# A change to a kernel

A Trainium2 kernel in raw Bass. Each change is traced through the code before it is run; then its result is given, and at the end why.

## The inputs

From the reference program:

~~~python
kernel_name = 'mk_prb_d1_jaxref_r4_2c641e'
~~~

The reference program's inputs, by name, type and shape:

~~~text
L0_attn_x: float32 [4, 2048, 256]
L0_attn_Wq: float32 [256, 256]
L0_attn_bq: float32 [256]
L0_attn_Wk: float32 [256, 256]
L0_attn_bk: float32 [256]
L0_attn_Wv: float32 [256, 256]
L0_attn_bv: float32 [256]
L0_ffn_g1: float32 [256]
L0_ffn_Wq: float32 [256, 256]
L0_ffn_Wdkv: float32 [256, 128]
L0_ffn_Wuk: float32 [128, 256]
L0_ffn_Wuv: float32 [128, 256]
L0_ffn_Wo: float32 [256, 256]
L0_ffn_g2: float32 [256]
L0_ffn_gate_w: float32 [256, 8]
L0_ffn_w1: float32 [8, 256, 512]
L0_ffn_w2: float32 [8, 512, 256]
~~~

## The kernel

This version passes the check below. Parts that the changes do not touch are left out, as marked.

~~~python
from contextlib import ExitStack
import concourse.bass as bass
from concourse import mybir
F32 = mybir.dt.float32
BF16 = mybir.dt.bfloat16
U32 = mybir.dt.uint32
ALU = mybir.AluOpType
ACT = mybir.ActivationFunctionType
AX_X = mybir.AxisListType.X
P = 128
B, S, D = 4, 2048, 256
T = B * S
H, DH = 16, 16
L = 128
E, F = 8, 512
KD = D // P
CT = 512
TT = CT // P
NC = S // CT
HG = 4
NG = H // HG
VW = 32
# ... lines 23 to 25 left out
Q_PART = (0, 0, 1, 1, 0, 2)
K_PART = (0, 1, 0, 1, 2, 0)
PAIR = HG // 2
HALF = 4 * DH
# ... lines 30 to 32 left out
SUMS = DH + 1
HEAD_PIECES = [(i, pc, min(CT, (i + 1) * P - pc * CT)) for i in range(KT) for pc in range(i // TT + 1)]
def together(width):
    return PAIR if PAIR * width <= CT else 1
PAIRS = [(h, together(width), (i, pc, width)) for i, pc, width in HEAD_PIECES for h in range(0, PAIR, together(width))]
N_PAIR = len(PAIRS)
N_LOAD = 16 * (4 * len(Q_PART) + 2)
N_STORE_O = 16 * HG
SUMS_LANDED = 16 * HG
# ... lines 42 to 44 left out
DIVIDED = RAW_LANDED + 1
QUOTIENT_STORED = DIVIDED + 16
SHARED = {}
HEAD_BLOCKS = 2 * B * NG
UNITS = HEAD_BLOCKS // 2
def wait_apart(eng, sem, value, apart):
    eng.wait_ge(sem, value)
    eng.sem_inc(apart, 1)
# ... lines 53 to 64 stand in the diff
    row, slots = half * HALF + g % 4 * DH, slice(g // 4 * PAIR, (g // 4 + 1) * PAIR)
    tile, part = ((q6, Q_PART), (k6, K_PART))[of]
    sp.dma_start(tile[row:row + DH, slots, :], qk_heads[of, part[g], heads, :, :].rearrange("h d t -> d h t")).then_inc(loaded, 16)
def store_neg(sp, q6, neg_hi, neg_lo, stored):
    for half in range(2):
        for r, part in enumerate((neg_hi, neg_lo)):
            row = half * HALF + NEG + r
            sp.dma_start(q6[row:row + 1, PAIR:HG, :].rearrange("a h (i p) -> a (h i) p", p=P),
                         part[half * PAIR * KT:(half + 1) * PAIR * KT, :]).then_inc(stored, 16)
def set_ones(eng, k6, ones, stored):
    for half in range(2):
        row = half * HALF + NEG
        for slot in range(PAIR, HG):
            eng.dma_start(k6[row:row + 2, slot, :].rearrange("r (c t) -> r c t", c=NC),
                          ones[0:2, :].unsqueeze(1).to_broadcast([2, NC, CT])).then_inc(stored, 16)
def gather_sums(eng, sums, sums_of, n, steps):
    for hh in range(HG):
        eng.dma_start(sums[hh * VW:(hh + 1) * VW, :], sums_of[n, hh, DH, :].rearrange("(q j) -> q j", q=VW)).then_inc(steps, 16)
# ... lines 83 to 93 left out
    nc.gpsimd.affine_select(out=mask_q[:, :, :], in_=mask_q[:, :, :], compare_op=ALU.is_ge, fill=-BIG,
                            base=HALF, pattern=[[-HALF, 3], [1, P]], channel_multiplier=-1)
    return nc.gpsimd.affine_select(out=mask_k[:, :, :], in_=mask_k[:, :, :], compare_op=ALU.is_ge, fill=-BIG,
                                   base=-HALF, pattern=[[HALF, 3], [-1, P]], channel_multiplier=1)
# ... lines 98 to 101 left out
def score_halves(nc, banks, q6, k6, h, heads, piece, ident_b, mask_q):
    i, pc, width = piece
    diagonal = pc == i // TT
    last = [None, None]
    for k in range(heads):
        for half in range(2):
# ... lines 108 to 117 left out
def phase1_project(nc, apart, x_v, w, xn_v, qk_parts, v_dram, head_qkv, qk_heads, v_units, units):
    q6, k6, _ = units[0]
    with ExitStack() as ctx:
# ... lines 121 to 135 stand in the diff
        wuv = sb("p1_wuv", [P, D])
        g1 = sb("p1_g1", [P, KD])
        half = sb("p1_minus_half", [P, TT])
# ... lines 139 to 141 left out
        heads = sb("p1_heads", [P, 2, TT, 3, D])
# ... lines 143 to 145 left out
        xn = sb("p1_xn", [P, 2, TT, D])
# ... lines 147 to 157 left out
        vx = sb("p1_vx", [P, 2, TT, H, VW])
# ... lines 159 to 167 left out
        w_loaded = sem("p1_w_loaded")
        consts = sem("p1_consts")
# ... lines 170 to 181 left out
        hT_done = sem("p1_hT_done")
# ... lines 183 to 189 stand in the diff
        part2_done = sem("p1_part2_done")
        c_done = sem("p1_c_done")
# ... lines 192 to 200 stand in the diff
        maxima_steps = sem("p1_maxima_steps")
        next_loaded = sem("p1_next_loaded")
        maxima_stored = sem("p1_maxima_stored")
        block = ctx.enter_context(nc.Block())
        QUIET = B // 2
        def chunks(eng, body):
# ... lines 207 to 212 left out
        SPOTS = 12
        WITH_PAIRS = NC * (B - QUIET) - 1
        def pairs_beside(n, spot):
# ... lines 216 to 218 left out
            first, end = j * N_PAIR // WITH_PAIRS, (j + 1) * N_PAIR // WITH_PAIRS
            return range(first + spot * (end - first) // SPOTS, first + (spot + 1) * (end - first) // SPOTS)
        def uses(b, c):
            return (NC // 2) * b + c // 2
        @block.sync
        def _(sp):
# ... lines 225 to 232 left out
            for i, name in enumerate(("q", "k", "v")):
                sp.dma_start(wh[:, :, i, :], w[f"attn_W{name}"].rearrange("(k p) n -> p k n", p=P)).then_inc(w_loaded, 16)
                sp.dma_start(bh[:, i, :], w[f"attn_b{name}"].partition_broadcast(P)).then_inc(w_loaded, 16)
            def store_xn(b, c, n):
                wait_apart(sp, xn_done, n + 1, apart)
                sp.dma_start(xn_v[b, c], xn[:, c % 2, :, :]).then_inc(xn_stored[c % 2], 16)
            def load_x(b, c):
                sp.dma_start(x[:, c % 2, :, :], x_v[b, c]).then_inc(x_loaded[c % 2], 16)
            def store_parts(b, c, n, j):
                wait_apart(sp, part2_done, 4 * n + j + 1, apart)
                sp.dma_start(qk_parts[j // 2, :, b, (j % 2) * P:(j % 2 + 1) * P, c * CT:(c + 1) * CT]
                             .rearrange("a p t -> p a t"), parts[:, c % 2, j, :, :]).then_inc(parts_stored[c % 2], 16)
            store_xn(0, 0, 0)
            load_x(0, 2)
            LOAD_SPOTS = 4
            def load_beside(n, spot):
                at = LOAD_SPOTS * (n - NC) + spot
# ... lines 250 to 268 stand in the diff
                load_beside(n, 0)
# ... lines 270 to 281 left out
                if not follows:
                    wait_apart(sp, maxima_steps, 4, apart)
                    store_neg(sp, q6, neg_hi, neg_lo, maxima_stored)
# ... lines 285 to 302 stand in the diff
        @block.gpsimd
        def _(pool):
            nc.gpsimd.memset(ident_b[:, :], 0.0)
            nc.gpsimd.memset(ident[:, :], 0.0).then_inc(consts, 1)
            nc.gpsimd.memset(half[:, :], -0.5)
            nc.gpsimd.memset(plus_half[:, :], 0.5).then_inc(consts, 1)
            nc.gpsimd.memset(vx[:, :, :, :, :], 0.0).then_inc(consts, 1)
            wait_apart(pool, consts, 3, apart)
            nc.gpsimd.affine_select(out=ident_b[:, :], in_=ident_b[:, :], compare_op=ALU.not_equal, fill=1.0,
                                    base=0, pattern=[[-1, P]], channel_multiplier=1)
            nc.gpsimd.affine_select(out=ident[:, :], in_=ident[:, :], compare_op=ALU.not_equal, fill=1.0,
                                    base=0, pattern=[[-1, P]], channel_multiplier=1).then_inc(consts, 1)
            nc.gpsimd.memset(vx[:, :, :, :, DH:DH + 1], 1.0).then_inc(consts, 1)
# ... lines 316 to 320 left out
            def inverse_rms(n, s):
                wait_apart(pool, ss_done, n + 1, apart)
                nc.gpsimd.tensor_scalar(meansq[:, :], ss[:, :], 1.0 / D, EPS_RMS, ALU.mult, ALU.add).then_inc(mean_done, 1)
                wait_apart(pool, mean_done, n + 1, apart)
                nc.gpsimd.tensor_tensor(rrms[:, :], meansq[:, :], half[:, :], ALU.pow).then_inc(rrms_done, 1)
                nc.gpsimd.tensor_tensor(rms[:, s, :], meansq[:, :], plus_half[:, :], ALU.pow).then_inc(rms_done, 1)
# ... lines 327 to 454 left out
        def _(act):
# ... lines 456 to 468 left out
            act.wait_ge(consts, 5)
# ... lines 470 to 472 left out
            def body(b, c, n, follows):
# ... lines 474 to 479 left out
                act.wait_ge(v_done, 2 * n)
# ... lines 481 to 487 stand in the diff
                        copy_hT(n + 1, (c + 1) % 2, i)
                    act.wait_ge(v_done, 2 * n + i + 1)
                    nc.scalar.copy(vx[:, s, 2 * i:2 * i + 2, :, 0:DH],
# ... lines 491 to 493 left out
        def _(pe):
# ... lines 495 to 578 left out
def phase2_attend(nc, apart, qk_heads, v_units, o, head_qkv, attn_rows, first_units):
    SHARED["o"] = o
    sums_of = SHARED["sums"] = nc.dram_tensor("o_with_sums", [UNITS, HG, SUMS, S], F32, kind="Internal").ap()
    inverse_of = SHARED["inverse"] = nc.dram_tensor("o_inverse_sums", [UNITS, HG, S], F32, kind="Internal").ap()
    assert UNITS == B * NG
    STEPS = [(c, kt) for c in range(NC) for kt in range(TT * (c + 1))]
    N_STEP = len(STEPS)
    LAST = [max(i for i, (c, _) in enumerate(STEPS) if c == cc) for cc in range(NC)]
# ... lines 587 to 614 stand in the diff
        assert len(slots) == SLOTS
        q6, k6, vg = zip(*slots)
        probs = sb("p2_probs", [P, 2 * (LAG + 1), 2, CT])
        piece_max = sb("p2_piece_max", [P, 2, HG, KT, NC])
# ... lines 619 to 622 left out
        sums = sb("p2_sums", [P, HG * S // P])
        inverse = sb("p2_inverse", [P, HG * S // P])
        raw = sb("p2_raw", [P, S // 2])
        spread = sb("p2_spread", [P, S // 2])
        head_in = sb("p2_head_in", [P, 2, 3, H, DH])
# ... lines 628 to 634 left out
        head_o = sb("p2_head_o", [P, 2, H, DH])
# ... lines 636 to 638 left out
        consts = sem("p2_consts")
        loaded = [sem(f"p2_loaded{s}") for s in range(SLOTS)]
# ... lines 641 to 647 left out
# ... lines 648 to 654 stand in the diff
        head_scored = sem("p2_head_scored")
        head_max_done = sem("p2_head_max_done")
# ... lines 657 to 667 stand in the diff
        def pair_item(p):
            return 2 * p + sum(at <= p for at in TURNED_AT)
        def turn_item(u):
            return 2 * TURNED_AT[u - 1] + u - 1
        def units(body):
# ... lines 673 to 675 left out
        def _(sp):
# ... lines 677 to 679 left out
            def store_o(n, c):
                wait_apart(sp, pv_copied, NC * n + c + 1, apart)
                for hh in range(HG):
                    sp.dma_start(sums_of[n, hh, :, c * CT:(c + 1) * CT],
                                 pv_sb[hh * VW:hh * VW + SUMS, c % 2, :]).then_inc(o_stored[c % 2], 16)
            def load_sums(n):
                for slot in range(2):
                    wait_apart(sp, o_stored[slot], N_STORE_O * (1 + NC // 2 * (n + 1)), apart)
# ... lines 688 to 693 left out
            def load_values(n):
                wait_apart(sp, inverse_steps, INVERSE_STORED * (n + 1), apart)
                if n:
                    wait_apart(sp, quotient_steps, QUOTIENT_STORED * n, apart)
                load_raw(sp, raw, spread, sums_of, inverse_of, n, quotient_steps)
# ... lines 699 to 707 stand in the diff
                for i in range(N_STEP):
# ... lines 709 to 722 stand in the diff
                        store_values(n - 2)
                    if n and i == 15:
# ... lines 725 to 735 stand in the diff
            nc.gpsimd.memset(neg_max[:, :], 0.0)
            nc.gpsimd.memset(minus_one[:, :], -1.0).then_inc(consts, 1)
            wait_apart(pool, consts, 1, apart)
            pool.sem_inc(head_steps, 1)
# ... lines 740 to 748 stand in the diff
            def score_heads(m, u, loads, before):
                wait_apart(pool, head_loaded[u], 16 * loads, apart)
                step(nc.gpsimd.tensor_tensor(
                    terms[:, :, :, :], head_in[:, u, 0, :, :].unsqueeze(2).to_broadcast([P, H, H, DH]),
                    head_in[:, u, 1, :, :].unsqueeze(1).to_broadcast([P, H, H, DH]), ALU.mult), before + 1)
                width = DH // 2
# ... lines 755 to 766 left out
            def weigh_heads(m, u, stores, before):
# ... lines 768 to 772 left out
                width = H // 2
# ... lines 774 to 777 left out
                src, width = head_p[:, u, :, :], H // 2
                for k in range(4):
                    step(nc.gpsimd.tensor_tensor(head_sum[:, :, 0:width], src[:, :, 0:width],
                                                 src[:, :, width:2 * width], ALU.add), before + 5 + k)
                    src, width = head_sum[:, :, :], width // 2
                step(nc.gpsimd.tensor_tensor(head_inv[:, :], head_sum[:, :, 0], minus_one[:, :], ALU.pow), before + 9)
                wait_apart(pool, head_stored[u], 16 * stores, apart)
# ... lines 785 to 796 stand in the diff
                wait_apart(pool, quotient_steps, QUOTIENT_STORED * n + RAW_LANDED, apart)
                nc.gpsimd.tensor_tensor(raw[:, :], raw[:, :], spread[:, :], ALU.mult).then_inc(quotient_steps, 1)
            def body(n):
                for u in range(2):
# ... lines 801 to 807 stand in the diff
            with pool.Fori(1, UNITS - 1) as n:
                body(n)
                divide(n - 1)
            for u in range(2):
                shift_heads(2 * (UNITS - 1) + u, u)
# ... lines 813 to 820 stand in the diff
            for done in (neg_max_done, neg_hi_done):
                dve.sem_inc(done, 1)
            dve.sem_inc(head_done, 2)
            dve.wait_ge(consts, 1)
# ... lines 825 to 832 left out
            def reduce_maxima(n):
                dve.wait_ge(ring_free, RING + pair_item(N_PAIR * n - 1) + 2)
# ... lines 835 to 899 left out
        def _(pe):
# ... lines 901 to 936 left out
            def values(n, s, i):
                c, kt = STEPS[i]
# ... lines 939 to 941 left out
                pe.wait_ge(probs_done, 2 + 2 * (N_STEP * n + i) + 2)
# ... lines 943 to 947 left out
            def maxima(first, end):
                for p in range(first, end):
                    score_pair(p)
                    if p + 1 in TURNED_AT:
# ... lines 952 to 965 stand in the diff
# ... lines 966 to 968 left out
# ... lines 969 to 991 stand in the diff
        spread = sb("p3_spread", [P, S // 2])
        x2 = sb("p3_x2", [P, TT, D])
# ... lines 994 to 996 left out
        res = sb("p3_res", [P, 2, TT, D])
# ... lines 998 to 1009 left out
        base = sb("p3_base", [P, E])
# ... lines 1011 to 1020 left out
        count = sb("p3_count", [P, E])
        count_i = sb("p3_count_i", [P, E], mybir.dt.int32)
        tiles = sb("p3_tiles", [P, E])
        ends = sb("p3_ends", [P, E])
# ... lines 1025 to 1030 left out
        mla_ps = [bank(f"p3_mla{i}_ps") for i in range(2)]
        tT_ps = [bank(f"p3_tT{k}_ps") for k in range(KD)]
        small_ps = bank("p3_small_ps")
        logit_bank = bank("p3_logit_ps")
# ... lines 1035 to 1044 stand in the diff
        x2_done = sem("p3_x2_done")
        ss_done = sem("p3_ss_done")
        rms_steps = sem("p3_rms_steps")
        res_done = sem("p3_res_done")
# ... lines 1049 to 1070 left out
        def chunks(eng, body):
# ... lines 1072 to 1078 left out
        def uses(b, c):
            return (NC // 2) * b + c // 2
# ... lines 1081 to 1096 stand in the diff
            load_raw(sp, raw, spread, sums_of, inverse_of, UNITS - 1, last_quotient)
# ... lines 1098 to 1103 stand in the diff
            store_res(0, 0)
            def body(b, c, n, ahead):
                if ahead >= NC:
                    wait_apart(sp, res_done, n + 1, apart)
                    load(b + 1, c)
                if ahead >= 1:
                    wait_apart(sp, res_done, n + 2, apart)
# ... lines 1111 to 1114 left out
            wait_apart(sp, consts, 1, apart)
# ... lines 1116 to 1129 left out
                wait_apart(sp, place_stored[s], 16 * ALL // 2, apart)
# ... lines 1131 to 1137 stand in the diff
            exact = dict(allow_small_or_imprecise_dtypes=True)
            nc.gpsimd.iota(iota_e[:, :], [[1, E]], base=0, channel_multiplier=0, **exact)
# ... lines 1140 to 1147 stand in the diff
                wait_apart(pool, ss_done, n + 1, apart)
# ... lines 1149 to 1158 stand in the diff
                wait_apart(pool, pos_done, n + 1, apart)
# ... lines 1160 to 1165 left out
            for c in range(NC):
                wait_apart(pool, scattered[c], 16 * 2 * TT * B, apart)
        @block.vector
        def _(dve):
# ... lines 1170 to 1177 stand in the diff
                dve.wait_ge(loaded[c], N_LOADED * (b + 1))
                dve.wait_ge(res_done, n)
                dve.wait_ge(th_done, n)
# ... lines 1181 to 1187 stand in the diff
                for t in range(TT):
                    last = nc.vector.scalar_tensor_tensor(th[:, c, t, :], x2[:, t, :], rrms[:, t:t + 1], g2[:, :],
                                                          ALU.mult, ALU.mult)
                last.then_inc(th_done, 1)
            def add_x(b, c, n):
# ... lines 1193 to 1203 stand in the diff
                def link(ins):
# ... lines 1205 to 1278 left out
        def _(act):
# ... lines 1280 to 1299 left out
                    squares(n + 2)
# ... lines 1301 to 1307 stand in the diff
                for i in range(2):
# ... lines 1309 to 1315 stand in the diff
                pe.wait_ge(th_done, n + 1)
# ... lines 1317 to 1329 left out
            def ranks(n):
                pe.wait_ge(either_done, n + 1)
                pe.wait_ge(place_done, n)
                for t in range(TT):
                    nc.tensor.matmul(rank_ps[:, t, :], before[:, :], either[:, t, :], start=True, stop=t == 0)
                    for t0 in range(t):
                        nc.tensor.matmul(rank_ps[:, t, :], ones[:, :], either[:, t0, :], start=False, stop=t0 == t - 1)
# ... lines 1337 to 1346 stand in the diff
                if ahead >= 2:
# ... lines 1348 to 1350 left out
                ranks(n)
# ... lines 1352 to 1357 stand in the diff
    HH = H * H
    with ExitStack() as ctx:
# ... lines 1360 to 1366 stand in the diff
        rows = sb("p4_rows", [P, 2, RT, D])
# ... lines 1368 to 1381 left out
        hid_ps = [bank(f"p4_hid{i}_ps") for i in range(2)]
# ... lines 1383 to 1389 stand in the diff
        rT_copied = sem("p4_rT_copied")
# ... lines 1391 to 1416 left out
        def _(sp):
# ... lines 1418 to 1426 left out
            def body(g, has_blocks, first, last):
                for i in range(4):
# ... lines 1429 to 1437 left out
                    sp.dma_start(w2[:, u, :, :], w["ffn_w2"][bass.ds(e, 1), :, :].rearrange("a (k p) f -> p (a k) f", p=P)
                                 ).then_inc(w1_loaded[u], 16)
                    if has_blocks and i % 2 and not first:
                        load_block(2 * g + i // 2, i // 2)
# ... lines 1442 to 1451 stand in the diff
                nc.gpsimd.tensor_tensor(
# ... lines 1453 to 1517 left out
        def _(act):
# ... lines 1519 to 1561 left out
            for u in range(2):
# ... lines 1563 to 1569 stand in the diff
                for k in range(KD):
# ... lines 1571 to 1585 left out
            def second(n, u):
# ... lines 1587 to 1595 left out
            def body(g, has_blocks, first, last):
                for i in range(4):
# ... lines 1598 to 1600 left out
                        transpose_rows(n + 1, 1 - u, 2 * g + (i + 1) // 2)
# ... lines 1602 to 1608 stand in the diff
# ... lines 1609 to 1613 left out
        loaded = [sem(f"p5_loaded{i}") for i in range(NC)]
# ... lines 1615 to 1618 left out
        stored = [sem(f"p5_stored{i}") for i in range(NC)]
        block = ctx.enter_context(nc.Block())
        def chunks(eng, body):
# ... lines 1622 to 1625 left out
        def _(sp):
# ... lines 1627 to 1673 left out
def build(nc, w, out):
    dram = lambda name, shape, dt=F32: nc.dram_tensor(name, shape, dt, kind="Internal").ap()
    xn = dram("xn", [T, D])
# ... lines 1677 to 1679 left out
    res = dram("res", [T, D])
# ... lines 1681 to 1686 left out
    heads = dram("head_qkv", [T, 3 * D])
# ... lines 1688 to 1691 left out
    o_v = o.rearrange("(b k g) d (c t) -> b c (g d) k t", b=B, k=KD, c=NC)
    qk_heads = qk.rearrange("a p b (h d) t -> a p (b h) d t", d=DH)
    with ExitStack() as all_phases:
        apart = all_phases.enter_context(nc.semaphore("apart"))
# ... lines 1696 to 1722 left out
~~~

## The check

Each version is built for the chip and then run in the instruction-level simulator with its race detector on. The run must end, and the outputs must be finite and agree with the reference within bounds. A version can fail by a data race, a semaphore race, a deadlock, NaN or inf, wrong values, a read of memory that it has not written, or a refusal by the build. The simulator fills memory that was never written with NaN and refuses most reads of bytes that still belong to an earlier tile. The race detector takes semaphore waits and drains, with what follows from them, as order. Queue order serves between TensorE's matmuls and transposes, except in the row-tile case below; on another engine it does not order a compute instruction's write after an earlier compute instruction's read, whatever the distance. It also counts as data races, when nothing orders them, two engines on one PSUM bank and 32-partition quadrant, reads included; two matmuls from different row tiles of one tiling mode into one bank and quadrant; and two Pool instructions in which different Q7 cores both read or both write the same 16 partitions, the cores being counted from each operand's start partition. A wait on an engine's compute instruction covers its earlier compute instructions. Most reads of SBUF or PSUM bytes last written under another tensor's name are refused, padding included.

## Change 1, to the kernel above

~~~diff
--- before.py
+++ after.py
@@ -53,12 +53,15 @@
 def half_rows(half, second):
     return slice(half * HALF, half * HALF + PASS_ROWS[second])
 N_PART = 4 * len(Q_PART) + 2
-def load_part(sp, qk_heads, v_units, n, i, q6, k6, vg, loaded):
+def rows_of(v_units):
+    return v_units.rearrange("u t v -> (u t v)").rearrange("(b t x) -> b t x", b=B, t=S)
+def load_part(sp, qk_heads, v_rows, n, i, q6, k6, vg, loaded):
     if i >= N_PART - 2:
         i -= N_PART - 2
-        half = slice(i * S // 2, (i + 1) * S // 2)
+        half, group = slice(i * S // 2, (i + 1) * S // 2), n % NG
         sp.dma_start(vg[:, i * KT // 2:(i + 1) * KT // 2, :],
-                     v_units[bass.ds(n, 1), half, :].rearrange("a (k p) v -> p (a k) v", p=P)).then_inc(loaded, 16)
+                     v_rows[n // NG, half, group * HG * VW:(group + 1) * HG * VW].rearrange("(k p) v -> p k v", p=P)
+                     ).then_inc(loaded, 16)
         return
     half, g, of = i // 2 // len(Q_PART), i // 2 % len(Q_PART), i % 2
     heads = bass.ds(n * HG + half * PAIR, PAIR)
@@ -121,15 +124,17 @@
         sb = lambda name, shape, dt=F32: ctx.enter_context(nc.sbuf_tensor(name, shape, dt))
         sem = lambda name: ctx.enter_context(nc.semaphore(name))
         bank = lambda name: ctx.enter_context(nc.psum_tensor(name, [P, CT], F32))
-        shared = ExitStack()
-        keep = lambda name, shape, dt=F32: shared.enter_context(nc.sbuf_tensor(name, shape, dt))
+        shared = SHARED["stack"] = ExitStack()
+        keep = lambda name, shape, dt=F32: shared.enter_context(nc.sbuf_tensor(name, shape, dt, side="right"))
+        keep_sem = lambda name: shared.enter_context(nc.semaphore(name))
+        v_rows = rows_of(v_units)
         ident = keep("ident", [P, P])
         ident_b = keep("ident_b", [P, P], BF16)
         mask_q = keep("mask_q", [P, 3, P], BF16)
         mask_k = keep("mask_k", [P, 3, P], BF16)
         ones = keep("ones", [2, CT], BF16)
-        SHARED["until_attended"] = shared
         SHARED["consts"] = (ident, ident_b, mask_q, mask_k, ones)
+        SHARED["chunks"] = (x_v, xn_v, w)
         wq = sb("p1_wq", [P, KD, D])
         wdkv = sb("p1_wdkv", [P, KD, L])
         wuk = sb("p1_wuk", [P, D])
@@ -183,7 +188,7 @@
         qk_done = sem("p1_qk_done")
         heads_done = sem("p1_heads_done")
         heads_taken = sem("p1_heads_taken")
-        heads_stored = [sem(f"p1_heads_stored{s}") for s in range(2)]
+        heads_stored = [keep_sem(f"p1_heads_stored{s}") for s in range(2)]
         part0_done = sem("p1_part0_done")
         rest_done = sem("p1_rest_done")
         part1_done = sem("p1_part1_done")
@@ -192,9 +197,10 @@
         cT_done = sem("p1_cT_done")
         v_done = sem("p1_v_done")
         vx_done = sem("p1_vx_done")
-        xn_stored = [sem(f"p1_xn_stored{s}") for s in range(2)]
-        parts_stored = [sem(f"p1_parts_stored{s}") for s in range(2)]
-        vx_stored = [sem(f"p1_vx_stored{s}") for s in range(2)]
+        xn_stored = [keep_sem(f"p1_xn_stored{s}") for s in range(2)]
+        parts_stored = [keep_sem(f"p1_parts_stored{s}") for s in range(2)]
+        vx_stored = [keep_sem(f"p1_vx_stored{s}") for s in range(2)]
+        SHARED["stored"] = (xn_stored, parts_stored, vx_stored, heads_stored)
         unit_loaded = sem("p1_unit_loaded")
         row_scored = sem("p1_row_scored")
         row_free = sem("p1_row_free")
@@ -250,19 +256,17 @@
                 if at == 1:
                     for s in range(2):
                         wait_apart(sp, parts_stored[s], 16 * 4 * NC // 2, apart)
-                        wait_apart(sp, vx_stored[s], 16 * NG * NC // 2, apart)
+                        wait_apart(sp, vx_stored[s], 16 * NC // 2, apart)
+                        wait_apart(sp, heads_stored[s], 16 * NC // 2, apart)
                 first = LOAD_SPOTS * NC - 1
                 if 1 <= at <= first:
                     for i in range((at - 1) * N_PART // first, at * N_PART // first):
-                        load_part(sp, qk_heads, v_units, 0, i, *units[0], unit_loaded)
+                        load_part(sp, qk_heads, v_rows, 0, i, *units[0], unit_loaded)
                 at -= LOAD_SPOTS * NC
-                second = LOAD_SPOTS * NC * (B - 2) - 2
+                second = LOAD_SPOTS * NC * (B - 2) - 4
                 if 0 <= at < second:
                     for i in range(at * N_PART // second, (at + 1) * N_PART // second):
-                        load_part(sp, qk_heads, v_units, 1, i, *units[1], next_loaded)
-                if at == second:
-                    for _, k6_u, _ in units:
-                        set_ones(sp, k6_u, ones, next_loaded)
+                        load_part(sp, qk_heads, v_rows, 1, i, *units[1], next_loaded)
             def body(b, c, n, follows):
                 s = c % 2
                 store_parts(b, c, n, 0)
@@ -285,18 +289,15 @@
                 wait_apart(sp, heads_taken, TT * n + TT, apart)
                 sp.dma_start(head_qkv[b, c], heads[:, s, :, :, :].rearrange("p t i d -> p t (i d)")).then_inc(heads_stored[s], 16)
                 wait_apart(sp, vx_done, 2 * n + 2, apart)
-                for g in range(NG):
-                    sp.dma_start(v_dram[b, g, c * CT:(c + 1) * CT, :].rearrange("(t p) v -> p t v", p=P),
-                                 vx[:, s, :, g * HG:(g + 1) * HG, :].rearrange("p t h v -> p t (h v)")
-                                 ).then_inc(vx_stored[s], 16)
+                sp.dma_start(v_rows[b, c * CT:(c + 1) * CT, :].rearrange("(t p) x -> p t x", p=P),
+                             vx[:, s, :, :, :].rearrange("p t h v -> p t (h v)")).then_inc(vx_stored[s], 16)
             for b in range(B):
                 for c in range(NC):
+                    if b == 0 and c == 1:
+                        wait_apart(sp, consts, 7, apart)
+                        for _, k6_u, _ in units:
+                            set_ones(sp, k6_u, ones, next_loaded)
                     body(b, c, NC * b + c, b < B - 1 or c < NC - 1)
-            for s in range(2):
-                wait_apart(sp, xn_stored[s], 16 * B * NC // 2, apart)
-                wait_apart(sp, parts_stored[s], 16 * 4 * B * NC // 2, apart)
-                wait_apart(sp, vx_stored[s], 16 * NG * B * NC // 2, apart)
-                wait_apart(sp, heads_stored[s], 16 * B * NC // 2, apart)
             wait_apart(sp, unit_loaded, N_LOAD, apart)
             wait_apart(sp, next_loaded, N_LOAD + 16 * 4 * len(units), apart)
             wait_apart(sp, maxima_stored, 64, apart)
@@ -481,7 +482,7 @@
                 nc.scalar.copy(cT[:, :], cv_ps[:, :]).then_inc(cT_done, 1)
                 part0(b, c, n, s, 2)
                 part0(b, c, n, s, 3)
-                act.wait_ge(vx_stored[s], 16 * NG * uses(b, c))
+                act.wait_ge(vx_stored[s], 16 * uses(b, c))
                 for i in range(2):
                     if follows:
                         act.wait_ge(heads_done, TT * n)
@@ -587,28 +588,39 @@
     SLOTS = 3
     RING = 3
     LAG = 2
-    AHEAD = 6
     TOTAL = N_PAIR * (UNITS - 1)
-    diagonal_step = lambda c, kt: kt >= TT * c
-    step_cost = [CT + P // 4 - max(0, kt - TT * c) * P + P // 16 * diagonal_step(c, kt) for c, kt in STEPS]
-    pair_cost = [HALF + heads * width for _, heads, (_, _, width) in PAIRS]
-    STEPS_BY = [sum(step_cost[:i + 1]) / sum(step_cost) for i in range(N_STEP)]
-    PAIRS_BY = [sum(pair_cost[:m + 1]) / sum(pair_cost) for m in range(N_PAIR)]
-    END = STEPS_BY[N_STEP - AHEAD - 1]
-    def issued(n, i):
-        share = STEPS_BY[i]
-        work = share / END if n == 0 and share < END else n + 1 - END + share
-        whole = int(work + 1e-9)
-        return min(TOTAL, N_PAIR * whole + sum(by <= work - whole + 1e-9 for by in PAIRS_BY))
-    ISSUED = [[issued(n, i) for i in range(N_STEP)] for n in range(UNITS)]
-    assert all(ISSUED[n][N_STEP - AHEAD - 1] == N_PAIR * (n + 1) for n in range(UNITS - 1))
+    FIRST_UNIT = """
+        101 001 011 101 010 011 011 011 111 011 011 110 100 110 100 111 011 111 111 011
+        011 111 011 011 110 101 011 111 011 101 111 011 111 011 001 011 011 011 011 001"""
+    OTHER_UNITS = """
+        100 100 010 101 011 010 011 011 011 111 011 010 011 010 010 111 011 011 011 011
+        011 011 011 011 010 101 011 011 011 011 011 011 011 011 011 011 011 010 101 001"""
+    SPOTS = [[[int(k) for k in step] for step in unit.split()] for unit in (FIRST_UNIT, OTHER_UNITS)]
+    assert all(len(unit) == N_STEP for unit in SPOTS)
+    def spots_of(n):
+        return SPOTS[1 if n else 0]
+    ISSUED = [[0] * N_STEP for _ in range(UNITS)]
+    count = 0
+    for n in range(UNITS):
+        for i in range(N_STEP):
+            count = ISSUED[n][i] = min(TOTAL, count + sum(spots_of(n)[i]))
+    assert all(ISSUED[n][N_STEP - 7] >= N_PAIR * (n + 1) for n in range(UNITS - 1))
     NEGATED_AT = [min(N_PAIR * u + 1, TOTAL) for u in range(1, UNITS)]
     TURNED_AT = [min(N_PAIR * u + 3, TOTAL) for u in range(1, UNITS)]
     def before_step(n, i):
         return ISSUED[n][i - 1] if i else ISSUED[n - 1][N_STEP - 1] if n else 0
-    with SHARED["until_attended"], ExitStack() as ctx:
+    xn_stored, parts_stored, vx_stored, heads_stored = SHARED["stored"]
+    x_v, xn_v, w = SHARED["chunks"]
+    o_v = o.rearrange("(b k g) d (c t) -> b c (g d) k t", b=B, k=KD, c=NC)
+    v_rows = rows_of(v_units)
+    with ExitStack() as ctx:
         sb = lambda name, shape, dt=F32: ctx.enter_context(nc.sbuf_tensor(name, shape, dt))
         sem = lambda name: ctx.enter_context(nc.semaphore(name))
+        keep_sem = lambda name: SHARED["stack"].enter_context(nc.semaphore(name))
+        keep = lambda name, shape: SHARED["stack"].enter_context(nc.sbuf_tensor(name, shape, F32, side="right"))
+        first_x, first_xn = keep("first_x", [P, TT, D]), keep("first_xn", [P, TT, D])
+        first_oT, wo = keep("first_oT", [P, KD, CT]), keep("wo", [P, KD, D])
+        SHARED["first"] = (first_x, first_xn, first_oT, wo)
         ident, ident_b, mask_q, mask_k, ones = SHARED["consts"]
         slots = [*first_units, (sb("p2_q6", [P, HG, S], BF16), sb("p2_k6", [P, HG, S], BF16),
                                 sb("p2_vg", [P, KT, HG * VW]))]
@@ -648,7 +660,7 @@
         pv_done = sem("p2_pv_done")
         pv_copied = sem("p2_pv_copied")
         inverse_steps = sem("p2_inverse_steps")
-        quotient_steps = sem("p2_quotient_steps")
+        quotient_steps = keep_sem("p2_quotient_steps")
         ones_set = sem("p2_ones_set")
         head_loaded = [sem(f"p2_head_loaded{s}") for s in range(2)]
         head_steps = sem("p2_head_steps")
@@ -657,11 +669,15 @@
         head_shifted = sem("p2_head_shifted")
         head_probs_done = sem("p2_head_probs_done")
         head_done = sem("p2_head_done")
-        head_stored = [sem(f"p2_head_stored{s}") for s in range(2)]
-        o_stored = [sem(f"p2_o_stored{s}") for s in range(2)]
+        head_stored = [keep_sem(f"p2_head_stored{s}") for s in range(2)]
+        o_stored = [keep_sem(f"p2_o_stored{s}") for s in range(2)]
+        first_loaded = keep_sem("first_loaded")
+        wo_loaded = keep_sem("wo_loaded")
+        SHARED["attended"] = (quotient_steps, head_stored, o_stored, first_loaded, wo_loaded)
         block = ctx.enter_context(nc.Block())
         HEADS_AT = (12, 14)
         INVERSE_AT = 10
+        HEADS_STORED_AT = (7, 14)
         def turn_of(s, i):
             return (N_STEP * s + i) % (LAG + 1)
         assert SLOTS * N_STEP % (LAG + 1) == 0
@@ -699,9 +715,17 @@
             def store_values(n):
                 wait_apart(sp, quotient_steps, QUOTIENT_STORED * n + DIVIDED, apart)
                 store_quotient(sp, o, raw, n, quotient_steps)
+            def load_heads(m, u):
+                wait_apart(sp, head_done, m + 1, apart)
+                sp.dma_start(head_in[:, u, :, :, :].rearrange("p i h d -> p (i h d)"), head_qkv[m]).then_inc(head_loaded[u], 16)
+            def store_heads(m, u):
+                wait_apart(sp, head_done, 2 + m + 1, apart)
+                sp.dma_start(attn_rows[m], head_o[:, u, :, :].rearrange("p h d -> p (h d)")).then_inc(head_stored[u], 16)
             sp.sem_inc(loaded[0], N_LOAD)
             sp.sem_inc(loaded[1], N_LOAD)
             sp.sem_inc(neg_stored, 64)
+            for u in range(2):
+                load_heads(u, u)
             set_ones(sp, k6[2], ones, ones_set)
             for n in range(UNITS):
                 s = n % SLOTS
@@ -709,14 +733,25 @@
                     if n + 2 < UNITS and 2 * i < N_PART:
                         wait_apart(sp, pv_done, LAG + 1 + N_STEP * n + 2 * i, apart)
                         for part in range(2 * i, 2 * i + 2):
-                            load_part(sp, qk_heads, v_units, n + 2, part, *slots[(s + 2) % SLOTS], loaded[(s + 2) % SLOTS])
+                            load_part(sp, qk_heads, v_rows, n + 2, part, *slots[(s + 2) % SLOTS], loaded[(s + 2) % SLOTS])
                     if n and i == 1:
                         store_o(n - 1, NC - 1)
                     if n and i == 2:
                         load_sums(n - 1)
+                    if i in HEADS_STORED_AT:
+                        u = HEADS_STORED_AT.index(i)
+                        store_heads(2 * n + u, u)
+                        if n + 1 < UNITS:
+                            load_heads(2 * n + 2 + u, u)
                     for c in range(NC - 1):
                         if i == (LAST[c] + LAG + 2) // 2:
                             store_o(n, c)
+                    if n == 0 and i == 5:
+                        for slot in range(2):
+                            wait_apart(sp, xn_stored[slot], 16 * B * NC // 2, apart)
+                            wait_apart(sp, parts_stored[slot], 16 * 4 * B * NC // 2, apart)
+                            wait_apart(sp, vx_stored[slot], 16 * B * NC // 2, apart)
+                            wait_apart(sp, heads_stored[slot], 16 * B * NC // 2, apart)
                     if n and i == 6:
                         store_inverse(n - 1)
                     if n > 1 and i == 14:
@@ -725,11 +760,12 @@
                         load_values(n - 1)
                 if n + 1 < UNITS:
                     store_neg_rows(n + 1, (s + 1) % SLOTS)
+            sp.dma_start(wo[:, :, :], w["ffn_Wo"].rearrange("(k p) n -> p k n", p=P)).then_inc(wo_loaded, 16)
+            sp.dma_start(first_oT[:, :, :], o_v[0, 0]).then_inc(first_loaded, 16)
+            sp.dma_start(first_xn[:, :, :], xn_v[0, 0]).then_inc(first_loaded, 16)
+            sp.dma_start(first_x[:, :, :], x_v[0, 0]).then_inc(first_loaded, 16)
             store_o(UNITS - 1, NC - 1)
             store_values(UNITS - 2)
-            for slot in range(2):
-                wait_apart(sp, o_stored[slot], N_STORE_O * (1 + NC // 2 * UNITS), apart)
-            wait_apart(sp, quotient_steps, QUOTIENT_STORED * (UNITS - 1), apart)
         @block.gpsimd
         def _(pool):
             nc.gpsimd.memset(piece_max[:, :, :, :, :], -3e38)
@@ -740,9 +776,6 @@
             STEPS_A, STEPS_B = 4, 10
             def steps(scored, weighed):
                 return 1 + STEPS_A * scored + STEPS_B * weighed
-            def load_heads(m, u):
-                pool.dma_start(head_in[:, u, :, :, :].rearrange("p i h d -> p (i h d)"),
-                               head_qkv[bass.ds(m, 1), :, :].rearrange("a p d -> p (a d)")).then_inc(head_loaded[u], 16)
             def step(ins, count):
                 ins.then_inc(head_steps, 1)
                 wait_apart(pool, head_steps, count, apart)
@@ -785,12 +818,7 @@
                 step(nc.gpsimd.tensor_tensor(head_o[:, u, :, :], terms[:, :, :, 0], terms[:, :, :, 1], ALU.add), before + 10)
                 nc.gpsimd.tensor_tensor(head_o[:, u, :, :], head_o[:, u, :, :],
                                         head_inv[:, :].unsqueeze(2).to_broadcast([P, H, DH]), ALU.mult).then_inc(head_done, 1)
-                wait_apart(pool, head_done, 2 + m + 1, apart)
-                pool.dma_start(attn_rows[bass.ds(m, 1), :, :].rearrange("a p d -> p (a d)"),
-                               head_o[:, u, :, :].rearrange("p h d -> p (h d)")).then_inc(head_stored[u], 16)
             wait_apart(pool, head_steps, 1, apart)
-            load_heads(0, 0)
-            load_heads(1, 1)
             for u in range(2):
                 score_heads(u, u, 1, steps(u, 0))
             def divide(n):
@@ -801,7 +829,6 @@
                     shift_heads(2 * n + u, u)
                 for u in range(2):
                     weigh_heads(2 * n + u, u, n, steps(2 * n + 2, 2 * n + u))
-                    load_heads(2 * n + 2 + u, u)
                 for u in range(2):
                     score_heads(2 * n + 2 + u, u, n + 2, steps(2 * n + 2 + u, 2 * n + 2))
             body(0)
@@ -813,8 +840,6 @@
             for u in range(2):
                 weigh_heads(2 * (UNITS - 1) + u, u, UNITS - 1, steps(2 * UNITS, 2 * (UNITS - 1) + u))
             divide(UNITS - 2)
-            for u in range(2):
-                wait_apart(pool, head_stored[u], 16 * UNITS, apart)
         @block.vector
         def _(dve):
             dve.sem_inc(ring_free, RING)
@@ -952,14 +977,15 @@
                         transpose_max(1 + TURNED_AT.index(p + 1))
             def body(n, s):
                 for i in range(N_STEP):
+                    done = before_step(n, i)
+                    ends = [min(TOTAL, done + sum(spots_of(n)[i][:k + 1])) for k in range(3)]
                     scores(n, s, i, 0)
+                    maxima(done, ends[0])
                     scores(n, s, i, 1)
-                    done, upto = before_step(n, i), ISSUED[n][i]
-                    cut = done + (upto - done + 1) // 2
-                    maxima(done, cut)
+                    maxima(ends[0], ends[1])
                     if i >= LAG:
                         values(n, s, i - LAG)
-                    maxima(cut, upto)
+                    maxima(ends[1], ends[2])
                 for i in range(N_STEP - LAG, N_STEP):
                     values(n, s, i)
             units(body)
@@ -969,23 +995,24 @@
 SORTED = E * CAP + E * ROW_TILE
 def phase3_route(nc, apart, x_v, xn_v, o_v, w, sorted_rows, res_v, pos_v, gates_v, table):
     sums_of, inverse_of, o = SHARED["sums"], SHARED["inverse"], SHARED["o"]
+    quotients_before, head_stored, o_stored, first_loaded, wo_loaded = SHARED["attended"]
+    first_x, first_xn, first_oT, wo = SHARED["first"]
+    ident = SHARED["consts"][0]
     with ExitStack() as ctx:
         sb = lambda name, shape, dt=F32: ctx.enter_context(nc.sbuf_tensor(name, shape, dt))
         sem = lambda name: ctx.enter_context(nc.semaphore(name))
         bank = lambda name: ctx.enter_context(nc.psum_tensor(name, [P, CT], F32))
-        ident = sb("p3_ident", [P, P])
         before = sb("p3_before", [P, P], BF16)
         ones = sb("p3_ones", [P, P], BF16)
         iota_e = sb("p3_iota_e", [P, E])
         iota_tile = sb("p3_iota_tile", [P, N_TILE])
         half = sb("p3_minus_half", [P, TT])
         zeros = sb("p3_zeros", [P, D])
-        wo = sb("p3_wo", [P, KD, D])
         gate_w = sb("p3_gate_w", [P, KD, E])
         g2 = sb("p3_g2", [P, D])
-        x = sb("p3_x", [P, NC, TT, D])
-        xn = sb("p3_xn", [P, NC, TT, D])
-        oT = sb("p3_oT", [P, NC, KD, CT])
+        x = [first_x, *(sb(f"p3_x_in{c}", [P, TT, D]) for c in range(1, NC))]
+        xn = [first_xn, *(sb(f"p3_xn_in{c}", [P, TT, D]) for c in range(1, NC))]
+        oT = [first_oT, *(sb(f"p3_oT_in{c}", [P, KD, CT]) for c in range(1, NC))]
         sums = sb("p3_sums", [P, HG * S // P])
         inverse = sb("p3_inverse", [P, HG * S // P])
         raw = sb("p3_raw", [P, S // 2])
@@ -1035,10 +1062,9 @@
         logit_ps = logit_bank[:, 0:TT * E].rearrange("p (t e) -> p t e", e=E)
         rank_ps = small_ps[:, 0:TT * E].rearrange("p (t e) -> p t e", e=E)
         total_ps = small_ps[:, TT * E:TT * E + E]
-        w_loaded = sem("p3_w_loaded")
         small_loaded = sem("p3_small_loaded")
         consts = sem("p3_consts")
-        loaded = [sem(f"p3_loaded{c}") for c in range(NC)]
+        loaded = [first_loaded, *(sem(f"p3_loaded{c}") for c in range(1, NC))]
         last_inverse = sem("p3_last_inverse")
         last_quotient = sem("p3_last_quotient")
         mla_done = sem("p3_mla_done")
@@ -1081,16 +1107,17 @@
         @block.sync
         def _(sp):
             def load(b, c):
-                sp.dma_start(oT[:, c, :, :], o_v[b, c]).then_inc(loaded[c], 16)
-                sp.dma_start(xn[:, c, :, :], xn_v[b, c]).then_inc(loaded[c], 16)
-                sp.dma_start(x[:, c, :, :], x_v[b, c]).then_inc(loaded[c], 16)
-            gather_sums(sp, sums, sums_of, UNITS - 1, last_inverse)
-            sp.dma_start(wo[:, :, :], w["ffn_Wo"].rearrange("(k p) n -> p k n", p=P)).then_inc(w_loaded, 16)
-            load(0, 0)
+                sp.dma_start(oT[c][:, :, :], o_v[b, c]).then_inc(loaded[c], 16)
+                sp.dma_start(xn[c][:, :, :], xn_v[b, c]).then_inc(loaded[c], 16)
+                sp.dma_start(x[c][:, :, :], x_v[b, c]).then_inc(loaded[c], 16)
+            load(0, 1)
             sp.dma_start(g2[:, :], w["ffn_g2"].partition_broadcast(P)).then_inc(small_loaded, 16)
             sp.dma_start(gate_w[:, :, :], w["ffn_gate_w"].rearrange("(k p) n -> p k n", p=P)).then_inc(small_loaded, 16)
-            for c in range(1, NC):
-                load(0, c)
+            load(0, 2)
+            for slot in range(2):
+                wait_apart(sp, o_stored[slot], N_STORE_O * (1 + NC // 2 * UNITS), apart)
+            gather_sums(sp, sums, sums_of, UNITS - 1, last_inverse)
+            load(0, 3)
             wait_apart(sp, last_inverse, INVERTED, apart)
             scatter_inverse(sp, inverse, inverse_of, UNITS - 1, last_inverse)
             wait_apart(sp, last_inverse, INVERSE_STORED, apart)
@@ -1098,6 +1125,9 @@
             wait_apart(sp, last_quotient, DIVIDED, apart)
             store_quotient(sp, o, raw, UNITS - 1, last_quotient)
             wait_apart(sp, last_quotient, QUOTIENT_STORED, apart)
+            wait_apart(sp, quotients_before, QUOTIENT_STORED * (UNITS - 1), apart)
+            for u in range(2):
+                wait_apart(sp, head_stored[u], 16 * UNITS, apart)
             def store_res(b, c):
                 sp.dma_start(res_v[b, c], res[:, c % 2, :, :]).then_inc(res_stored[c % 2], 16)
             wait_apart(sp, res_done, 1, apart)
@@ -1131,7 +1161,6 @@
         @block.gpsimd
         def _(pool):
             nc.gpsimd.memset(zeros[:, :], 0.0).then_inc(consts, 1)
-            nc.gpsimd.memset(ident[:, :], 0.0)
             nc.gpsimd.memset(ones[:, :], 1.0)
             nc.gpsimd.memset(half[:, :], -0.5)
             nc.gpsimd.memset(ones_e[:, :], 1.0)
@@ -1140,8 +1169,6 @@
             nc.gpsimd.iota(iota_tile[:, :], [[1, N_TILE]], base=0, channel_multiplier=0, **exact)
             nc.gpsimd.iota(region[:, :], [[CAP, E]], base=0, channel_multiplier=0, **exact).then_inc(consts, 1)
             wait_apart(pool, consts, 2, apart)
-            nc.gpsimd.affine_select(out=ident[:, :], in_=ident[:, :], compare_op=ALU.not_equal, fill=1.0,
-                                    base=0, pattern=[[-1, P]], channel_multiplier=1)
             nc.gpsimd.affine_select(out=before[:, :], in_=ones[:, :], compare_op=ALU.is_gt, fill=0.0,
                                     base=0, pattern=[[1, P]], channel_multiplier=-1).then_inc(consts, 1)
             def inverse_rms(n):
@@ -1149,10 +1176,10 @@
                 nc.gpsimd.tensor_scalar(rrms[:, :], ss[:, :], 1.0 / D, EPS_RMS, ALU.mult, ALU.add).then_inc(rms_steps, 1)
                 wait_apart(pool, rms_steps, 2 * n + 1, apart)
                 nc.gpsimd.tensor_tensor(rrms[:, :], rrms[:, :], half[:, :], ALU.pow).then_inc(rms_steps, 1)
+            inverse_rms(0)
+            inverse_rms(1)
             wait_apart(pool, last_quotient, RAW_LANDED, apart)
             nc.gpsimd.tensor_tensor(raw[:, :], raw[:, :], spread[:, :], ALU.mult).then_inc(last_quotient, 1)
-            inverse_rms(0)
-            inverse_rms(1)
             def body(b, c, n, ahead):
                 if ahead >= 2:
                     inverse_rms(n + 2)
@@ -1170,8 +1197,6 @@
             dve.wait_ge(consts, 3)
             nc.vector.tensor_copy(base[:, :], region[:, :]).then_inc(chain, 1)
             dve.wait_ge(chain, 1)
-            dve.wait_ge(last_inverse, SUMS_LANDED)
-            nc.vector.reciprocal(inverse[:, :], sums[:, :]).then_inc(last_inverse, 1)
             dve.wait_ge(small_loaded, 32)
             LINKS = 10
             def add_attention(b, c, n):
@@ -1181,7 +1206,7 @@
                 for i in range(2):
                     dve.wait_ge(mla_done, 2 * n + i + 1)
                     nc.vector.tensor_tensor(x2[:, 2 * i:2 * i + 2, :], mla_ps[i][:, :].rearrange("p (t d) -> p t d", d=D),
-                                            xn[:, c, 2 * i:2 * i + 2, :], ALU.add).then_inc(x2_done, 1)
+                                            xn[c][:, 2 * i:2 * i + 2, :], ALU.add).then_inc(x2_done, 1)
             def scale_rms(b, c, n):
                 dve.wait_ge(rms_steps, 2 * n + 2)
                 dve.wait_ge(scattered[c], 16 * 2 * TT * b)
@@ -1193,11 +1218,13 @@
                 s = c % 2
                 dve.wait_ge(res_stored[s], 16 * uses(b, c))
                 dve.wait_ge(x2_done, 2 * n + 2)
-                nc.vector.tensor_tensor(res[:, s, :, :], x[:, c, :, :], x2[:, :, :], ALU.add).then_inc(res_done, 1)
+                nc.vector.tensor_tensor(res[:, s, :, :], x[c][:, :, :], x2[:, :, :], ALU.add).then_inc(res_done, 1)
             for c in range(2):
                 add_attention(0, c, c)
                 add_x(0, c, c)
                 scale_rms(0, c, c)
+            dve.wait_ge(last_inverse, SUMS_LANDED)
+            nc.vector.reciprocal(inverse[:, :], sums[:, :]).then_inc(last_inverse, 1)
             def body(b, c, n, ahead):
                 s = c % 2
                 links = [0]
@@ -1301,7 +1328,6 @@
             chunks(act, body)
         @block.tensor
         def _(pe):
-            pe.wait_ge(consts, 3)
             def project(b, c, n):
                 pe.wait_ge(loaded[c], N_LOADED * (b + 1))
                 pe.wait_ge(x2_done, 2 * n)
@@ -1309,7 +1335,7 @@
                     for t in range(2):
                         tok = (2 * i + t) * P
                         for k in range(KD):
-                            last = nc.tensor.matmul(mla_ps[i][:, t * D:(t + 1) * D], oT[:, c, k, tok:tok + P], wo[:, k, :],
+                            last = nc.tensor.matmul(mla_ps[i][:, t * D:(t + 1) * D], oT[c][:, k, tok:tok + P], wo[:, k, :],
                                                     start=k == 0, stop=k == KD - 1)
                     last.then_inc(mla_done, 1)
             def transpose_th(c, n):
@@ -1337,10 +1363,11 @@
                 for t in range(TT):
                     last = nc.tensor.matmul(total_ps, ones[:, :], either[:, t, :], start=t == 0, stop=t == TT - 1)
                 last.then_inc(rank_done, 1)
-            pe.wait_ge(w_loaded, 16)
+            pe.wait_ge(wo_loaded, 16)
             for n in range(2):
                 project(0, n, n)
             pe.wait_ge(small_loaded, 32)
+            pe.wait_ge(consts, 3)
             transpose_th(0, 0)
             def body(b, c, n, ahead):
                 logits_of(n)
@@ -1352,6 +1379,7 @@
             chunks(pe, body)
 def phase4_experts(nc, apart, head_qkv, w, sorted_rows, expert_rows, attn_rows, table):
     NB = T // P - HEAD_BLOCKS
+    ident = SHARED["consts"][0]
     QUADS, ALL_QUADS = NB // 2, N_TILE // 4
     RT = ROW_TILE // P
     FB = F // P
@@ -1360,7 +1388,6 @@
         sb = lambda name, shape, dt=F32: ctx.enter_context(nc.sbuf_tensor(name, shape, dt))
         sem = lambda name: ctx.enter_context(nc.semaphore(name))
         bank = lambda name: ctx.enter_context(nc.psum_tensor(name, [P, CT], F32))
-        ident = sb("p4_ident", [P, P])
         table_sb = sb("p4_table", [1, 2, N_TILE], mybir.dt.int32)
         w1 = sb("p4_w1", [P, 2, KD, F])
         w2 = sb("p4_w2", [P, 2, FB, D])
@@ -1383,7 +1410,6 @@
         y_ps = [bank(f"p4_y{t}_ps") for t in range(RT)]
         q_ps = [bank(f"p4_q{i}_ps") for i in range(2)]
         w_loaded = sem("p4_w_loaded")
-        consts = sem("p4_consts")
         w1_loaded = [sem(f"p4_w1_loaded{i}") for i in range(2)]
         rows_loaded = [sem(f"p4_rows_loaded{i}") for i in range(2)]
         rT_done = sem("p4_rT_done")
@@ -1442,10 +1468,6 @@
             quads(sp, body)
         @block.gpsimd
         def _(pool):
-            nc.gpsimd.memset(ident[:, :], 0.0).then_inc(consts, 1)
-            wait_apart(pool, consts, 1, apart)
-            nc.gpsimd.affine_select(out=ident[:, :], in_=ident[:, :], compare_op=ALU.not_equal, fill=1.0,
-                                    base=0, pattern=[[-1, P]], channel_multiplier=1).then_inc(consts, 1)
             def weigh_values(n, u):
                 wait_apart(pool, exp_done, n + 1, apart)
                 wait_apart(pool, pv_added, n + 1, apart)
@@ -1563,7 +1585,6 @@
                 act.wait_ge(y_stored[u], 16 * N_TILE // 2)
         @block.tensor
         def _(pe):
-            pe.wait_ge(consts, 2)
             def transpose_rows(n, u, j):
                 pe.wait_ge(rows_loaded[u], 16 * (j + 1))
                 pe.wait_ge(rT_copied, n)
@@ -1602,7 +1623,7 @@
                     second(n, u)
             quads(pe, body)
 def phase5_combine(nc, apart, res_v, attn_v, pos_v, gates_v, expert_rows, out_v):
-    with ExitStack() as ctx:
+    with SHARED["stack"], ExitStack() as ctx:
         sb = lambda name, shape, dt=F32: ctx.enter_context(nc.sbuf_tensor(name, shape, dt))
         sem = lambda name: ctx.enter_context(nc.semaphore(name))
         res = sb("p5_res", [P, NC, TT, D])
~~~

### Trace

1. Hunks in order.
- `rows_of`, `load_part`: V in DRAM becomes rows `[b, t, 512]`.
- Phase 1 stack: shared constants go to `side="right"`; `xn_stored`, `parts_stored`, `vx_stored`, `heads_stored` outlive the phase.
- `load_beside`: V count drops, `heads_stored` wait added; `set_ones` moves to b=0, c=1.
- One V store per chunk; the four end-of-block store waits go; act's `vx_stored` threshold changes.
- Phase 2: `SPOTS` tables, right-side `first_x`, `first_xn`, `first_oT`, `wo`, head DMAs move from Pool to SP, phase 1 store waits at n=0, i=5, closing waits removed, PE pair order changes.
- Phase 3: inherited tensors and semaphores, per-chunk inputs, reordered loads, reciprocal and divide.
- Phases 4 and 5: `ident` inherited; the shared stack closes in phase 5.

2. V layout. `(b t x)` with t=2048 gives x=16·128·2048/(4·2048)=512=H·VW. Unit n=6 reads batch 1, columns 256:384, heads 8 to 11. Each half has 1024 rows, k=8, fitting `vg[:, i*8:(i+1)*8, :]`. The store writes `(h v)`=512 columns. Reader and writer agree. One store adds 16; two chunks per slot per batch give 32=`16 * NC // 2`, and eight give 128=`16 * B * NC // 2`. Act waits `16 * uses(b, c)`, so the counts agree.

3. Do units 0, 1 and 2 read DRAM before it is written? At n=4, spot 1 SP waits 128 on each `parts_stored`, 32 on `vx_stored` and 32 on `heads_stored`. All three units are batch 0. Phase 2 loads of unit 2 and head blocks 0 and 1 rest on those waits; the exact block view is left out. Later head blocks are loaded from i=7, past the i=5 waits. That DRAM side has its order.

4. Head semaphores. DVE starts `head_done` at 2. `load_heads(m, u)` waits m+1: m=0 needs 1, m=2 needs 3, which is block 0's weighing; m=31 needs 32, block 29. So `head_in[u]` is free. `store_heads(m, u)` waits m+3, its own final multiply. Pool's next write of `head_o[u]` waits `head_stored[u]` at 16·stores.

5. Can SP at i=7 block in a cycle? It waits for `weigh_heads(2n)`, whose ScalarE part is at step 14. The PV copy of chunk 1 needs the slot stored at `store_o(n-1, 3)`, i=1; chunk 2 needs `store_o(n, 0)`, i=3. Only chunk 3 needs `store_o(n, 1)`, at i=7 after the wait, and chunk 3 ends at step 39. Pool reaches body(n) after `divide(n-2)`, whose data came at i=15 of unit n-1. For n=1, no earlier divide exists. For n=15, `score_heads(30)` and `(31)` use loads issued in unit 14. No cycle shows in the printed lines.

6. Pair tables. Pieces number 40; the pair list has 24+48=72 entries. `FIRST_UNIT` gives 40 in its first twenty steps and 32 through step 33, so 72 at `N_STEP - 7`, then 82. `OTHER_UNITS` gives 35+27=62 there and 72 in all: unit 1 has 144 at the check. The assertion holds, and `min(TOTAL, ...)` ends the list. The consumer bodies are left out; nothing printed breaks their ring order.

7. Removed block in phase 1. The last body, n=15, s=1, issues `sp.dma_start(head_qkv[b, c], heads[:, s, ...]).then_inc(heads_stored[s], 16)` and then the vx store. The remaining waits are `unit_loaded`, `next_loaded` and `maxima_stored`. `store_neg` was issued before these two, so reaching 64 says nothing about them. Question: do their SBUF sources stay intact? `heads` comes from `sb`, in `ctx`, closed at phase end. Only the semaphores and constants were kept; the source was not.

8. Addresses, relative to the left end after `first_units`. Printed phase 1 tensors before `heads`: `wq` 2048, `wdkv` 1024, `wuk` 1024, `wuv` 1024, `g1` 8, `half` 16, about 5.1 KB, plus three unseen lines. `heads` is 2·4·3·256·4=24576 bytes; slot 1 starts 12288 in. With nothing unseen it spans about 17.4 to 29.7 KB; with some 17 KB unseen, about 35 to 47 KB. Phase 2 starts with `p2_q6` 0 to 16384, `p2_k6` to 32768, `p2_vg` to 40960, `p2_probs` to 65536. Each plausible place of `heads` slot 1 meets `p2_k6`, `p2_vg` or `p2_probs`.

9. Are those writes ordered after the store's read? `set_ones(sp, k6[2], ones, ones_set)` is issued before phase 2's wait on `heads_stored`; its slots PAIR to HG occupy 24576 to 32768. Activation writes `p2_probs` from step 0 on its own semaphores. The wait `wait_apart(sp, heads_stored[slot], 16 * B * NC // 2, apart)` comes only at n=0, i=5, on SP. Issue order on SP is no completion order: the DMA completion count is what the Trainium skill (DMA: Bandwidth & Descriptors) gives as order. Block exit is a candidate for order, but the stores run on DMA engines, not SP's own pipeline, and no printed wait covers them. The suspicion survives.

10. Same pattern at phase 2's end. `pv_sb`, `raw` and `head_o` may still be read by stores when phase 3 starts; the `o_stored` wait comes after `load(0, 1)` and `load(0, 2)`. Phase 3 starts lower if the units are released, so overlap cannot be formed from these lines.

11. Phase 3 data. `first_oT` reads batch 0 (units 0 to 3); `load_values(14)` waited `QUOTIENT_STORED * 14`, covering units 0 to 13. `first_xn` follows the i=5 wait. Later batches are loaded after the closing quotient waits. Pool runs `inverse_rms(0)` and `(1)` before waiting for `RAW_LANDED`, DVE does both chunks before the reciprocal, and `load(0, 1)` precedes the gather: no cycle. PE waits `wo_loaded`, then `consts` 3 before transposing with the inherited `ident`, which phase 1 wrote under the same name.

12. Space. The right side gains 3·4096+2048=14336 bytes in phase 2. The left total has unseen tensors and cannot be formed.

13. Weighing. Counts, layout and queue cycles come out consistent. The outstanding item is the last `heads` store reading SBUF that phase 2 rewrites before SP's i=5 wait. This would be met at the start of phase 2 as an unordered read and write. The uncertainty is the unseen placement and whatever block exit orders. A data race is the expected first failure.

Verdict before the run: it fails with a data race (chance of passing: 42 in 100).

### Result

The version failed with a data race.

~~~text
RaceCondition: Single-core race (core 0)
WRITE(p2_k6) without proper synchronization with prior op READ(p1_heads) that updates p1_heads_stored1 to 128, but this WRITE only waited on p1_heads_stored1 >= 112. Both are SDMA packets (numbered per (queue, engine) ring, over the whole run, in the order their producers registered them): prior is packets on HWDGE queue of SP (qSPDynamicHW) engines 0,1,2,3,4,5,6,7,8,9,10,11,12,13,14,15 (#201 on engine 0); current is packets on HWDGE queue of SP (qSPDynamicHW) engines 0,1 (#205 on engine 0): the two DMAs spray these bytes over their engines differently (or the simulator does not know which eng [cut]
Prior Instruction I-491 :  SP DMACopy out=[dt.float32@head_qkv_set+5898240:[[768, 128], [98304, 4], [1, 768]]] in=[dt.float32@p1_heads_set+3072:[[6144, 128], [768, 4], [1, 768]]] queue=qSPDynamicHW mode=Copy oob_is_err=True cce_op=AluOpType.bypass single_packet=False ant_dge_precooked=True  update:S[p1_heads_stored1]+=16
Current Instruction I-3622 :  SP DMACopy out=[dt.bfloat16@p2_k6_set+266240:[[8192, 2], [512, 4], [1, 512]]] in=[dt.bfloat16@ones_set:[[512, 2], [0, 4], [1, 512]]] queue=qSPDynamicHW mode=Copy oob_is_err=True cce_op=AluOpType.bypass single_packet=False ant_dge_precooked=False  update:S[p2_ones_set]+=16
~~~

## Trying a fix

Steps 7 to 9 found it: the unfinished READ(p1_heads) lifts p1_heads_stored1 from 112 to 128, while the `set_ones` write of p2_k6 has waited only to 112. The sources get waits before release; step 10's phase 2 stores show the same pattern and get their waits too.

~~~diff
--- before.py
+++ after.py
@@ -299,4 +299,9 @@
                             set_ones(sp, k6_u, ones, next_loaded)
                     body(b, c, NC * b + c, b < B - 1 or c < NC - 1)
+            for s in range(2):
+                wait_apart(sp, xn_stored[s], 16 * B * NC // 2, apart)
+                wait_apart(sp, parts_stored[s], 16 * 4 * B * NC // 2, apart)
+                wait_apart(sp, vx_stored[s], 16 * B * NC // 2, apart)
+                wait_apart(sp, heads_stored[s], 16 * B * NC // 2, apart)
             wait_apart(sp, unit_loaded, N_LOAD, apart)
             wait_apart(sp, next_loaded, N_LOAD + 16 * 4 * len(units), apart)
@@ -767,4 +772,8 @@
             store_o(UNITS - 1, NC - 1)
             store_values(UNITS - 2)
+            for slot in range(2):
+                wait_apart(sp, o_stored[slot], N_STORE_O * (1 + NC // 2 * UNITS), apart)
+                wait_apart(sp, head_stored[slot], 16 * UNITS, apart)
+            wait_apart(sp, quotient_steps, QUOTIENT_STORED * (UNITS - 1), apart)
         @block.gpsimd
         def _(pool):
~~~

The first block now ends only after `heads_stored` reaches 128 and the other phase 1 stores finish; the second ends after its own stores. Counts match the later waits, which remain as harmless repeats. Right-side preloads, merged V rows and pair tables stay. No space is added. A later hidden race, likely in phase 3's left-out lines, is the main remaining risk. Chance of passing: 82 in 100.

The patched version passed the check.

The run confirms that the restored waits before release remove the reported race; the patched version was not run on a chip. The first hunk cures it. The second adds phase 2 waits that no run tested alone: the pattern named in step 10 is the printed order, but whether later tensors land on `pv_sb`, `raw` or `head_o` rests on unseen placement. The patch gives up store overlap across both phase ends and leaves the later waits as repeats.

## Why change 1 failed

The deciding rule is the Trainium skill's (DMA: Bandwidth & Descriptors): the full completion count says that a DMA has landed, and nothing orders DMAs across engines. Within one ring a later write does follow an earlier read, but these two DMAs are spread differently over their engines. Before the change, phase 1's closing waits protected the source. A chip could therefore store wrong Q, K, V bytes into `head_qkv`, though no run shows how often.

The trace in hindsight. The verdict before the run was right. Steps 7 to 9 decided it. Step 8's placement rested on left-out lines; the message confirms an overlap with `p2_k6`. Step 9 left block exit open, and the result shows that it did not cover the store. Step 10's doubt about `pv_sb`, `raw` and `head_o` stays open: the message does not concern them, and the patched version restores phase 2's closing waits without showing that they were needed.

To carry over. When a store's completion wait moves past the end of a phase, look for the first writes of the next phase on the bytes that the store reads. Either the SBUF tensor, not only its semaphore, stays allocated until that wait, or each such write must be ordered after the store's read in another way.
